# A change to a kernel

A Trainium2 kernel in raw Bass. Each change is traced through the code before it is run; then its result is given, and at the end why.

## The inputs

The reference program's inputs, by name, type and shape:

~~~text
x: float32 [4, 256, 256]
ctx_1024: float32 [4, 256, 128]
g_xattn: float32 [1]
g_ffn: float32 [1]
L0_xattn_in_proj_w: float32 [256, 128]
L0_xattn_conv_w: float32 [256, 4]
L0_xattn_conv_b: float32 [256]
L0_xattn_x_proj_w: float32 [40, 256]
L0_xattn_dt_proj_w: float32 [256, 8]
L0_xattn_dt_proj_b: float32 [256]
L0_xattn_A_log: float32 [256, 16]
L0_xattn_D: float32 [256]
L0_ffn_w_gate: float32 [1024, 256]
L0_ffn_w_up: float32 [1024, 256]
L0_ffn_w_down: float32 [256, 1024]
~~~

## The kernel

This version passes the check below. Parts that the changes do not touch are left out, as marked.

~~~python
import math
from contextlib import ExitStack
import concourse.bass as bass
from concourse import mybir
F32 = mybir.dt.float32
BF16 = mybir.dt.bfloat16
ALU = mybir.AluOpType
ACT = mybir.ActivationFunctionType
AX = mybir.AxisListType
P = 128
B, L, E = 4, 256, 256
DM, DS, DR, DC = 128, 16, 8, 4
I = 1024
HALF = E // P
LC = L // P
# ... lines 16 to 21 stand in the diff
LN_EPS = 1e-5
Q_EPS = 1e-5
# ... lines 24 to 26 left out
DT0 = 96
class Chain:
    def __init__(self, sem, per_batch):
        self.sem, self.per_batch = sem, per_batch
    def begin(self, eng, batch):
        self.eng, self.base, self.count = eng, batch * self.per_batch, 0
        return self
    def __call__(self, ins):
        self.count += 1
        ins.then_inc(self.sem, 1)
        self.eng.wait_ge(self.sem, self.base + self.count)
    def end(self):
        assert self.count == self.per_batch, (self.count, self.per_batch)
def gated_ssm_ffn(nc, x, ctx_1024, g_xattn, g_ffn, in_proj_w, conv_w, conv_b, x_proj_w, dt_proj_w, dt_proj_b,
                  A_log, D, w_gate, w_up, w_down, ident, hadamard, out):
    stack = ExitStack()
    with stack:
        def sb(name, shape, dt=F32):
            return stack.enter_context(nc.sbuf_tensor(name, shape, dt))
        def sem(name):
            return stack.enter_context(nc.semaphore(name))
        xs = sb("xs", [P, B, LC, E])
        ctxs = sb("ctxs", [P, B, LC, DM])
        ctxT = sb("ctxT", [DM, B, L])
        id32 = sb("id32", [P, P])
# ... lines 52 to 54 left out
        inw = sb("inw", [P, HALF, DM])
        inwk = sb("inwk", [P, DC, HALF, DM])
        inwT = sb("inwT", [DM, DC, E])
        xpw = sb("xpw", [DR + 2 * DS, E])
        xpwT = sb("xpwT", [P, HALF, DT0 + DR])
        dtw = sb("dtw", [P, HALF, DT0 + DR])
        dtwT = sb("dtwT", [DT0 + DR, E])
        cw = sb("cw", [P, HALF, DC])
        cb = sb("cb", [P, HALF])
        dtb = sb("dtb", [P, HALF])
        dskip = sb("dskip", [P, HALF])
        alog = sb("alog", [P, HALF, DS])
        aneg = sb("aneg", [P, HALF, DS])
        gates = sb("gates", [P, 2])
        tg = sb("tg", [P, 2])
        onesf = sb("onesf", [P, P])
        eps_c = sb("eps_c", [P, 1])
        one_c = sb("one_c", [P, 1])
        magic_c = sb("magic_c", [P, 1])
        zero_c = sb("zero_c", [P, 1])
        st1 = sb("st1", [P, B * LC, 6])
        mv1 = sb("mv1", [P, B * LC, 2])
        ln1 = sb("ln1", [P, B * LC])
        r1 = sb("r1", [P, B * LC])
        nt1 = sb("nt1", [P, B * LC])
        ve1 = sb("ve1", [P, B * LC])
# ... lines 81 to 83 left out
        conv = sb("conv", [P, HALF, L])
# ... lines 85 to 95 left out
        du = sb("du", [P, 2, HALF, L])
        skip = sb("skip", [P, 2, HALF, L])
        Bs = sb("Bs", [P, RING, NB, L])
        decay = sb("decay", [P, RING, HALF, NB, L])
        drive = sb("drive", [P, RING, HALF, NB, L])
# ... lines 101 to 106 left out
        ln2 = sb("ln2", [P, LC])
        r2 = sb("r2", [P, LC])
# ... lines 109 to 114 stand in the diff
        us = sb("us", [P, LC])
        q = sb("q", [P, LC, E], BF16)
# ... lines 117 to 137 left out
        BC, GP, UP = (stack.enter_context(nc.psum_tensor(n, [P, 2 * 512], F32)) for n in ("BC", "GP", "UP"))
        PB, PC = BC[:, 0:512], BC[:, 512:1024]
        PY = stack.enter_context(nc.psum_tensor("PY", [P, 512], F32))
        X = stack.enter_context(nc.psum_tensor("X", [P, 512], F32))[:]
        bank4, bank5 = GP[:, 0:512], GP[:, 512:1024]
# ... lines 143 to 146 left out
        ld_consts, ld_ctx0, ld_inw, ld_taps, ld_small, ld_ctx, ld_x, ld_had, ld_gate = (
            sem(n) for n in ("ld_consts", "ld_ctx0", "ld_inw", "ld_taps", "ld_small", "ld_ctx", "ld_x", "ld_had",
                             "ld_gate"))
        ld_conv, ld_w = sem("ld_conv"), [sem(f"ld_w{i}") for i in range(3)]
        zeroed, consts, decay_zeroed = sem("zeroed"), sem("consts"), sem("decay_zeroed")
        pe_setup, act_setup, dve_setup = sem("pe_setup"), sem("act_setup"), sem("dve_setup")
        act_gate, dve_aneg, dve_consts = sem("act_gate"), sem("dve_aneg"), sem("dve_consts")
        dve_stat1, act_r1, dve_r1 = sem("dve_stat1"), sem("act_r1"), sem("dve_r1")
        wabs_done, pe_wsum, dve_winv, pool_wt, dve_wq, pe_wT, dve_wT = (
            sem(n) for n in ("wabs_done", "pe_wsum", "dve_winv", "pool_wt", "dve_wq", "pe_wT", "dve_wT"))
        pe_B, act_B, act_decay, pool_drive, dve_scan, pe_C, dve_prod, pe_acc = (
            sem(n) for n in ("pe_B", "act_B", "act_decay", "pool_drive", "dve_scan", "pe_C", "dve_prod", "pe_acc"))
        pe_xin, dve_inwk, act_conv, act_u, pe_xdbl, dve_split, act_dtlo, pe_draw = (
            sem(n) for n in ("pe_xin", "dve_inwk", "act_conv", "act_u", "pe_xdbl", "dve_split", "act_dtlo", "pe_draw"))
        act_spread, act_sp, delta_ready, du_ready, dve_zn, act_sz, pe_szT, act_szT, pe_y, dve_x2 = (
            sem(n) for n in ("act_spread", "act_sp", "delta_ready", "du_ready", "dve_zn", "act_sz", "pe_szT", "act_szT",
                             "pe_y", "dve_x2"))
        dve_stat2, act_r2, dve_q, pe_qT, dve_qT, pe_gate, pe_up, act_sg, dve_mul = (
            sem(n) for n in ("dve_stat2", "act_r2", "dve_q", "pe_qT", "dve_qT", "pe_gate", "pe_up", "act_sg", "dve_mul"))
# ... lines 166 to 172 stand in the diff
        had_built, dve_fold = sem("had_built"), sem("dve_fold")
        dve_once = sem("dve_once")
        act_r2_link = Chain(sem("act_r2_link"), 1)
        act_sp_link = Chain(sem("act_sp_link"), 1)
        pool_stage = sem("pool_stage")
        dve_split_link = Chain(sem("dve_split_link"), 3)
        dve_gs, dve_dq = sem("dve_gs"), sem("dve_dq")
        dve_ln_link = Chain(sem("dve_ln_link"), 11)
        dve_sc_link = Chain(sem("dve_sc_link"), 2)
# ... lines 182 to 193 stand in the diff
                link(ops.tensor_scalar(spm[:], spe[:], 1.0, 1.0, ALU.mult, ALU.add))
                link(ops.tensor_scalar(spm[:], spm[:], 1.0, -1.0, ALU.mult, ALU.add))
                link(ops.tensor_tensor(spm[:], spm[:], spe[:], ALU.subtract))
            if part == 1:
                if n >= 2:
                    eng.wait_ge(act_decay, STEPS * (n - 1))
                link(ops.tensor_tensor(spl[:], spl[:], spm[:], ALU.subtract))
                ops.tensor_tensor(delta[:, n % 2], spl[:], spr[:], ALU.add).then_inc(delta_ready, 1)
# ... lines 202 to 208 stand in the diff
                    last = ops.tensor_scalar(skip[:, n % 2, h], u[:, n % 2, h], dskip[:, h:h + 1], 1.0,
                                             ALU.mult, ALU.mult)
                last.then_inc(skip_ready, 1)
                link.end()
        @block.sync
        def _(sp):
            cr = tiles(ctx_1024)
            sp.dma_start(ctxs[:, 0], cr[:, 0:LC]).then_inc(ld_ctx0, 16)
            sp.dma_start(inw[:], in_proj_w.rearrange("(h p) d -> p h d", p=P)).then_inc(ld_inw, 16)
            sp.dma_start(xpw[:], x_proj_w).then_inc(ld_small, 16)
            sp.wait_ge(zeroed, 1)
            sp.dma_start(dtw[:, :, DT0:DT0 + DR], dt_proj_w.rearrange("(h p) r -> p h r", p=P)).then_inc(ld_small, 16)
# ... lines 221 to 236 left out
        def _(pe):
            def setup():
                pe.wait_ge(ld_consts, 16)
                pe.wait_ge(ld_ctx0, 16)
# ... lines 241 to 261 stand in the diff
                        last = nc.tensor.transpose((PC if at < 512 else PY)[:, at % 512:at % 512 + P], ctxs[:, b, c], id32[:])
                last.then_inc(pe_setup, 1)
            def B_rows(m):
                b, j = divmod(m, STEPS)
                pe.wait_ge(dve_split, b + 1)
                if m >= 1:
                    pe.wait_ge(act_B, m)
                else:
                    pe.wait_ge(act_setup, 4)
# ... lines 271 to 274 left out
            def C_rows(m):
                b, j = divmod(m, STEPS)
                pe.wait_ge(dve_split, b + 1)
# ... lines 278 to 284 stand in the diff
                last.then_inc(pe_C, 1)
            def row_pick(r):
                return sel[:, r:r + 1].to_broadcast([3 * 2 * DS, P])
            def accumulate(g):
                b, j = divmod(g, STEPS)
# ... lines 290 to 300 left out
                if j == STEPS - 1:
                    pe.wait_ge(skip_ready, b + 1)
                    for h in range(HALF):
                        for c in range(LC):
                            last = nc.tensor.matmul(PY[:, E * c + P * h:E * c + P * (h + 1)],
                                                    skip[:, b % 2, h, P * c:P * (c + 1)], id32[:],
                                                    is_transpose=True, start=False, stop=(h == HALF - 1 and c == LC - 1),
# ... lines 308 to 318 stand in the diff
                    pe.wait_ge(dve_qT, n - 2)
                for h in range(HALF):
                    for d in range(DC):
                        last = nc.tensor.matmul(front_bank(n)[:, L * h + d:L * (h + 1)],
                                                inwT[:, DC - 1 - d, P * h:P * (h + 1)], ctxT[:, n, 0:L - d],
                                                start=(d == 0), stop=(d == DC - 1))
                last.then_inc(pe_xin, 1)
            def x_dbl(n):
                pe.wait_ge(act_u, n + 1)
                if n == 0:
                    pe.wait_ge(act_setup, 3)
                if n >= 2:
                    pe.wait_ge(act_conv, n - 1)
                if n >= 4:
                    pe.wait_ge(dve_out, LC * (n - 3))
                for h in range(HALF):
                    last = nc.tensor.matmul(front_bank(n)[0:DT0 + DR, 0:L], xpwT[:, h, :], u[:, n % 2, h, :],
                                            start=(h == 0), stop=(h == HALF - 1))
# ... lines 337 to 347 stand in the diff
                pe.wait_ge(act_sz, k + 1)
                if k >= 1 and k + 1 < B:
                    pe.wait_ge(act_spread, k + 2)
                if k + 1 == B:
                    pe.wait_ge(dve_out, LC * (k - 2))
                for h in range(HALF):
                    for c in range(LC):
                        last = nc.tensor.transpose((bank5 if k == 0 else X)[:, E * c + P * h:E * c + P * (h + 1)],
                                                   sz[:, h, P * c:P * (c + 1)], id32[:])
                last.then_inc(pe_szT, 1)
            def tokens_T(f):
                pe.wait_ge(dve_q, f + 1)
                if f + 1 < B:
                    pe.wait_ge(act_szT, f + 2)
                else:
                    pe.wait_ge(dve_out, LC * (f - 1))
                for c in range(LC):
                    for h in range(HALF):
                        last = nc.tensor.transpose(X.bitcast(BF16)[:, L * h + P * c:L * h + P * (c + 1)],
                                                   q[:, c, P * h:P * (h + 1)], id16[:])
                last.then_inc(pe_qT, 1)
            def gate(f, t):
                pe.wait_ge(dve_qT, f + 1)
                if f == 0 and t == 0:
                    pe.wait_ge(dve_wT, 6)
                    pe.wait_ge(act_spread, 2)
                    pe.wait_ge(act_szT, 1)
                elif t == 0 and f < B - 1:
                    pe.wait_ge(dve_out, LC * (f - 1) + 1)
                elif t == 0:
                    pe.wait_ge(act_tp, LC * f)
                elif 0 < f < B - 1:
                    pe.wait_ge(act_tq, LC * f)
                elif f == B - 1:
                    pe.wait_ge(act_tq, LC * f - 1)
                tokens_by(f, t, wgT, pe_gate)
            def up(f, t):
                pe.wait_ge(act_sg, LC * f + t + 1)
                tokens_by(f, t, wuT, pe_up)
# ... lines 387 to 393 left out
            def inter_T(f, t):
                if f < B - 1:
                    pe.wait_ge(pool_fold, LC * f + t + 1)
                else:
                    pe.wait_ge(dve_fold, FOLDS * (t + 1))
                if t == 1:
                    pe.wait_ge(act_tp, LC * f + 1)
                src = inter if f < B - 1 else fold
                for a in range(NI):
                    last = nc.tensor.transpose(GP[:, P * a:P * (a + 1)], src[:, t, P * a:P * (a + 1)], id32[:])
                last.then_inc(pe_tp, 1)
            def hadamard_mm(f, t):
# ... lines 406 to 419 left out
                dst = transform_bank(f, t)
# ... lines 421 to 429 left out
            def q2_T(f, t):
# ... lines 431 to 447 left out
            def down(f, t):
                pe.wait_ge(dve_q2T, LC * f + t + 1)
                for a in range(NI):
                    last = nc.tensor.matmul(down_bank(f, t)[:, 0:E], q2T[:, t, a, :], wdT[:, a, :],
                                            start=(a == 0), stop=(a == NI - 1))
                last.then_inc(pe_dn, 1)
            def weight_sum():
                pe.wait_ge(wabs_done, 3)
                pe.wait_ge(act_setup, 2)
                nc.tensor.matmul(bank7[:, 0:3], onesf[:], wsum[:], start=True, stop=True).then_inc(pe_wsum, 1)
            def weight_T(i):
# ... lines 459 to 465 left out
                for k in range(8):
# ... lines 467 to 469 left out
                        a, oh = 4 * part + k // 2, k % 2
                        blk = wq[:, m].rearrange("p (o a c) -> p o a c", o=HALF, a=NI)[:, oh, a, :]
# ... lines 472 to 478 stand in the diff
            B_rows(0)
            setup_late()
            B_rows(1)
            in_proj(1)
            C_rows(0)
            for m in range(2, AHEAD):
                B_rows(m)
            for k in range(B):
                p, f, n = k - 2, k - 1, k + 2
                old, new, front = p >= 0, f >= 0, n < B
                for s in range(STEPS):
# ... lines 490 to 527 stand in the diff
                        if front:
                            dt_proj(n)
                        if new:
                            inter_T(f, 0)
# ... lines 532 to 543 stand in the diff
            hadamard_mm(p, 1)
            tokens_T(f)
            gate(f, 0)
            gate(f, 1)
            q2_T(p, 0)
# ... lines 549 to 556 left out
            for t in range(LC):
                q2_T(f, t)
                down(f, t)
        @block.scalar
        def _(act):
# ... lines 562 to 578 stand in the diff
                act.wait_ge(delta_ready, b + 1)
                if m >= RING:
                    act.wait_ge(dve_scan, m - RING + 1)
                for h in range(HALF):
                    for n in range(NB):
                        last = nc.scalar.activation(decay[:, m % RING, h, n, 1:L], delta[:, b % 2, h, 1:L], ACT.Exp,
                                                    bias=zero_c[:], scale=aneg[:, h, NB * j + n:NB * j + n + 1])
# ... lines 586 to 598 stand in the diff
                    last.then_inc(act_u, 1)
                else:
                    act.wait_ge(act_conv, n - 1)
                    act.wait_ge(pe_xdbl, n - 1)
                    act.wait_ge(skip_ready, n - 1)
                    nc.scalar.activation(u[:, n % 2], conv[:], ACT.Silu, bias=zero_c[:]).then_inc(act_u, 1)
            def silu_z(n):
# ... lines 606 to 608 left out
                nc.scalar.activation(sz[:], zn[:], ACT.Silu, bias=zero_c[:]).then_inc(act_sz, 1)
            def dt_rows(n):
                act.wait_ge(pe_xdbl, n + 1)
                nc.scalar.copy(dtlo[DT0:DT0 + DR, :], front_bank(n)[DT0:DT0 + DR, 0:L]).then_inc(act_dtlo, 1)
            def softplus(n):
                link = act_sp_link.begin(act, n)
                act.wait_ge(pe_draw, n + 1)
# ... lines 616 to 622 stand in the diff
                act.wait_ge(act_spread, n + 1)
                link(nc.scalar.activation(spe[:], spa[:], ACT.Exp, bias=zero_c[:], scale=-1.0))
                nc.scalar.activation(spl[:], spe[:], ACT.Ln, bias=one_c[:]).then_inc(act_sp, 1)
                link.end()
            def gate_out(k):
# ... lines 628 to 630 left out
                nc.scalar.activation(szT[:], (bank5 if k == 0 else X).rearrange("p (c e) -> p c e", c=LC), ACT.Copy,
                                     scale=tg[:, 0:1]).then_inc(act_szT, 1)
            def rstd2(f):
# ... lines 634 to 636 left out
                nc.scalar.activation(r2[:], ln2[:], ACT.Exp, bias=zero_c[:], scale=-0.5).then_inc(act_r2, 1)
                link.end()
            def silu_gate(f, t):
                act.wait_ge(pe_gate, LC * f + t + 1)
                act.wait_ge(dve_gs, f + 1)
                nc.scalar.activation(sg[:, t], (GP, UP)[t][:], ACT.Silu, bias=zero_c[:], scale=gs[:, t:t + 1]).then_inc(act_sg, 1)
            def inter_out(f, t):
                act.wait_ge(pe_tp, LC * f + t + 1)
                nc.scalar.copy(hT[:, t].rearrange("p a c -> p (a c)"), GP[:]).then_inc(act_tp, 1)
# ... lines 646 to 651 left out
            def weight_abs(m):
                act.wait_ge(ld_w[m], 16)
                if m == 2:
                    act.wait_ge(wabs_done, 1)
                nc.scalar.activation(wabs, wnat[:, m], ACT.Abs, bias=zero_c[:],
                                     accum_out=wsum[:, m:m + 1]).then_inc(wabs_done, 1)
            def for_silu():
                nc.scalar.preload_act_table_set("silu_and_others")
            def for_exp():
# ... lines 661 to 674 stand in the diff
            act.wait_ge(pe_setup, 4)
# ... lines 676 to 694 stand in the diff
            for k in range(B):
                p, f, n = k - 2, k - 1, k + 2
# ... lines 697 to 707 stand in the diff
                    if s == 0:
                        if new:
# ... lines 710 to 715 left out
                    if s == 1:
                        if k >= 1:
                            gate_out(k)
                        if old:
# ... lines 720 to 727 stand in the diff
                    if s == 3:
                        if front:
                            conv_out(n)
                        if old:
                            quant_down(p, 1)
                    if s == 4:
                        if new or k + 1 < B:
# ... lines 735 to 754 stand in the diff
            quant_down(p, 0)
            for_silu()
            quant_down(p, 1)
            silu_gate(f, 0)
# ... lines 759 to 764 left out
        def _(pool):
            def drives(m):
                b, j = divmod(m, STEPS)
                pool.wait_ge(act_B, m + 1)
                pool.wait_ge(du_ready, b + 1)
                if m >= RING:
                    pool.wait_ge(dve_scan, m - RING + 1)
# ... lines 772 to 775 left out
                last.then_inc(pool_drive, 1)
            def fold_tile(f, t, stage):
                if stage == 0:
                    pool.wait_ge(dve_mul, LC * f + t + 1)
                    src, dst, done, gap = inter, fold, pool_stage, 4
                else:
                    pool.wait_ge(pool_stage, LC * f + t + 1)
                    src, dst, done, gap = fold, inter, pool_fold, 2
                src, dst = (v[:, t].rearrange("p (g s w) -> p g s w", s=2, w=gap * P) for v in (src, dst))
                nc.gpsimd.tensor_tensor(dst[:, :, 0, :], src[:, :, 0, :], src[:, :, 1, :], ALU.add)
                nc.gpsimd.tensor_tensor(dst[:, :, 1, :], src[:, :, 0, :], src[:, :, 1, :], ALU.subtract).then_inc(done, 1)
# ... lines 787 to 791 left out
            def build_hadamard():
                pool.wait_ge(ld_had, 16)
                pool.wait_ge(dve_wq, 3)
                v = had2.rearrange("p j i c -> p (j i) c")
# ... lines 796 to 801 stand in the diff
            nc.gpsimd.memset(onesf[:], 1.0)
            nc.gpsimd.memset(magic_c[:], MAGIC).then_inc(consts, 1)
# ... lines 804 to 810 stand in the diff
                for s in range(STEPS):
                    g = STEPS * k + s
                    if g + AHEAD < B * STEPS:
                        drives(g + AHEAD)
# ... lines 815 to 833 left out
        def _(dve):
            once = [0]
            def link_once(ins):
# ... lines 837 to 839 left out
            def newton(link, r, v, tmp):
                link(nc.vector.scalar_tensor_tensor(out=tmp, in0=r, scalar=-0.5, in1=v, op0=ALU.mult, op1=ALU.mult))
                link(nc.vector.tensor_tensor(tmp, tmp, r, ALU.mult))
# ... lines 843 to 854 stand in the diff
                if g >= RING:
                    dve.wait_ge(pe_acc, g - RING + 1)
                nc.vector.tensor_tensor(
                    prod[:, g % RING].rearrange("p h n l -> p h (n l)"),
                    state[:, g % STATES].rearrange("p h n l -> p h (n l)"),
                    PC.unsqueeze(1).to_broadcast([P, HALF, NB * L]), ALU.mult).then_inc(dve_prod, 1)
            def norm_z(n):
                dve.wait_ge(dve_r1, 1)
                if n >= 1:
                    dve.wait_ge(act_sz, n)
                for h in range(HALF):
                    i = HALF * n + h
                    last = nc.vector.tensor_scalar(zn[:, h], xs[:, n, h], mv1[:, i, 0:1], r1[:, i:i + 1],
                                                   ALU.subtract, ALU.mult)
                last.then_inc(dve_zn, 1)
            def split(n):
# ... lines 871 to 873 left out
                src = front_bank(n)[0:3 * k, 0:L]
# ... lines 875 to 878 left out
                nc.vector.tensor_tensor(bc3[2 * k:3 * k, n], res1[2 * k:3 * k], mid[2 * k:3 * k],
                                        ALU.subtract).then_inc(dve_split, 1)
                link.end()
            def residual(f):
                dve.wait_ge(pe_y, f + 1)
                dve.wait_ge(act_szT, f + 1)
                nc.vector.tensor_tensor(yg[:], PY[:].rearrange("p (c e) -> p c e", c=LC), szT[:],
                                        ALU.mult).then_inc(dve_x2, 1)
# ... lines 887 to 924 left out
            def fold_last(t):
                dve.wait_ge(dve_mul, LC * (B - 1) + t + 1)
                for i in range(FOLDS):
                    src, dst = ((inter, fold), (fold, inter))[i % 2]
                    src, dst = (v[:, t].rearrange("p (g s w) -> p g s w", s=2, w=(NI >> (i + 1)) * P) for v in (src, dst))
# ... lines 930 to 934 left out
            def absmax2(f, t):
                link = dve_sc_link.begin(dve, LC * f + t)
                dve.wait_ge(pe_h, LC * f + t + 1)
                a = am2[:, t:t + 1]
                link(nc.vector.tensor_reduce(a, transform_bank(f, t)[:], AX.X, ALU.max, apply_absolute_value=True))
                link(nc.vector.tensor_scalar(a, a, Q_EPS, 1.0 / QB, ALU.max, ALU.mult))
                nc.vector.reciprocal(sc2[:, t:t + 1], a).then_inc(dve_sc, 1)
                nc.vector.tensor_scalar(dq2[:, t:t + 1], a, wdn[:], None, ALU.mult).then_inc(dve_dq, 1)
                link.end()
            def round_down(f, t):
                dve.wait_ge(act_tq, LC * f + t + 1)
                nc.vector.tensor_scalar(q2[:, t], tq, MAGIC + QB - 1, MAGIC, ALU.min, ALU.subtract).then_inc(dve_q2, 1)
            def q2_out(f, t):
                dve.wait_ge(pe_q2T, LC * f + t + 1)
                nc.vector.tensor_scalar(q2T[:, t], q2_bank(f, t).bitcast(BF16).rearrange("p (a c) -> p a c", a=NI),
                                        -QB, None, ALU.max).then_inc(dve_q2T, 1)
            def result(f, t):
                dve.wait_ge(pe_dn, LC * f + t + 1)
                dve.wait_ge(dve_dq, LC * f + t + 1)
                if f >= 1:
                    dve.wait_ge(stored[t], 16 * f)
                nc.vector.scalar_tensor_tensor(out=ot[:, t], in0=down_bank(f, t)[:, 0:E], scalar=dq2[:, t:t + 1],
                                               in1=x2[:, f % 2, t], op0=ALU.mult, op1=ALU.add).then_inc(dve_out, 1)
            def weight_abs(m):
                dve.wait_ge(ld_w[m], 16)
                nc.vector.tensor_reduce(wsum[:, m:m + 1], wnat[:, m], AX.X, ALU.add,
                                        apply_absolute_value=True).then_inc(wabs_done, 1)
# ... lines 962 to 975 left out
            def first_norm():
# ... lines 977 to 982 left out
                last.then_inc(dve_stat1, 1)
                dve.wait_ge(dve_stat1, 1)
# ... lines 985 to 991 left out
            dve.wait_ge(ld_inw, 16)
            dve.wait_ge(ld_taps, 16)
            for k in range(DC):
                for h in range(HALF):
# ... lines 996 to 1001 stand in the diff
            nc.vector.tensor_scalar(aneg[:], aneg[:], -1.0, None, ALU.mult).then_inc(dve_aneg, 1)
            weight_abs(1)
# ... lines 1004 to 1019 stand in the diff
                        residual(f)
                    if s == 6 and new:
                        gate_times_up(f, 1)
                    if old:
                        if s == 1:
# ... lines 1025 to 1034 stand in the diff
                            stats2(f, dve_ln_link.begin(dve, f))
                        if k == 0:
                            weight_abs(2)
                    if s == 1:
                        if new:
                            quant_tokens(f, dve_ln_link)
                        if k == 0:
                            split(1)
# ... lines 1043 to 1055 stand in the diff
                                softplus_tail(1, dve, nc.vector, dve_front_link, part)
# ... lines 1057 to 1069 stand in the diff
                            weight_round(m)
                        for i in ((), (0, 1), (2, 3), (4, 5))[s - 4]:
# ... lines 1072 to 1120 left out
~~~

## The check

Each version is built for the chip and then run in the instruction-level simulator with its race detector on. The run must end, and the outputs must be finite and agree with the reference within bounds. A version can fail by a data race, a semaphore race, a deadlock, NaN or inf, wrong values, a read of memory that it has not written, or a refusal by the build. The simulator fills memory that was never written with NaN and refuses most reads of bytes that still belong to an earlier tile.

## Change 1, to the kernel above

~~~diff
--- before.py
+++ after.py
@@ -16,6 +16,7 @@
 NI = I // P
 NB = 2
 STEPS = DS // NB
+DVE_DRIVES = 2
 AHEAD = 4
 RING = 4
 STATES = 3
@@ -109,6 +110,7 @@
         nt2 = sb("nt2", [P, LC])
         xn = sb("xn", [P, LC, E])
         yg = xn
+        inw0T = xn[:, 0]
         amax = sb("amax", [P, LC])
         ainv = sb("ainv", [P, LC])
         gs = sb("gs", [P, LC])
@@ -166,7 +168,7 @@
         pool_fold, pe_tp, act_tp, pe_h, dve_sc, act_tq, dve_q2, pe_q2T, dve_q2T, pe_dn, dve_out = (
             sem(n) for n in ("pool_fold", "pe_tp", "act_tp", "pe_h", "dve_sc", "act_tq", "dve_q2", "pe_q2T", "dve_q2T",
                              "pe_dn", "dve_out"))
-        skip_ready = sem("skip_ready")
+        skip_ready, act_tap, dve_conv, dve_drive = (sem(n) for n in ("skip_ready", "act_tap", "dve_conv", "dve_drive"))
         stored = [sem(f"stored_{t}") for t in range(LC)]
         pool_front_link = Chain(sem("pool_front_link"), 4)
         dve_front_link = Chain(sem("dve_front_link"), 4)
@@ -182,12 +184,16 @@
         block = stack.enter_context(nc.Block())
         def front_bank(n):
             return bank4 if n < 2 else X
+        def dt_bank(n):
+            return bank5 if n == 0 else front_bank(n)
         def transform_bank(f, t):
             return BC if (f, t) in ((B - 2, 1), (B - 1, 0)) else UP
         def q2_bank(f, t):
             return (bank4 if t == 0 else X) if f < B - 2 else (X if (f, t) == (B - 1, 1) else PY[:])
         def down_bank(f, t):
             return bank5 if f < B - 2 and t == 0 else q2_bank(f, t)
+        def drives_before(m):
+            return m - DVE_DRIVES
         def softplus_tail(n, eng, ops, link, part):
             if part == 0:
                 eng.wait_ge(act_sp, n + 1)
@@ -202,7 +208,7 @@
             if part == 2:
                 if n >= 2:
                     eng.wait_ge(pe_y, n - 1)
-                    eng.wait_ge(pool_drive, STEPS * (n - 1))
+                    eng.wait_ge(pool_drive, drives_before(STEPS * (n - 1)))
                 eng.wait_ge(delta_ready, n + 1)
                 ops.tensor_tensor(du[:, n % 2], delta[:, n % 2], u[:, n % 2], ALU.mult).then_inc(du_ready, 1)
                 for h in range(HALF):
@@ -241,21 +247,33 @@
                 for c in range(LC):
                     last = nc.tensor.transpose(bank4[:, P * c:P * (c + 1)], ctxs[:, 0, c], id32[:])
                 last.then_inc(pe_setup, 1)
+                pe.wait_ge(ld_inw, 16)
+                for h in range(HALF):
+                    last = nc.tensor.transpose(bank5[:, P * h:P * (h + 1)], inw[:, h], id32[:])
+                last.then_inc(pe_setup, 1)
+            def setup_weights():
+                pe.wait_ge(ld_small, 16 * 2)
+                for h in range(HALF):
+                    last = nc.tensor.transpose(PY[:, P * h:P * h + DR + 2 * DS], xpw[:, P * h:P * (h + 1)],
+                                               id32[0:DR + 2 * DS, 0:DR + 2 * DS])
+                last.then_inc(pe_setup, 1)
+                for h in range(HALF):
+                    last = nc.tensor.transpose(PB[0:DT0 + DR, P * h:P * (h + 1)], dtw[:, h], id32[:])
+                last.then_inc(pe_setup, 1)
                 pe.wait_ge(dve_inwk, 2)
                 for k in range(DC):
                     for h in range(HALF):
                         last = nc.tensor.transpose(UP[:, E * k + P * h:E * k + P * (h + 1)], inwk[:, k, h], id32[:])
                 last.then_inc(pe_setup, 1)
-                pe.wait_ge(ld_small, 16 * 2)
-                for h in range(HALF):
-                    last = nc.tensor.transpose(bank5[:, P * h:P * h + DR + 2 * DS], xpw[:, P * h:P * (h + 1)],
-                                               id32[0:DR + 2 * DS, 0:DR + 2 * DS])
-                last.then_inc(pe_setup, 1)
-                for h in range(HALF):
-                    last = nc.tensor.transpose(PB[0:DT0 + DR, P * h:P * (h + 1)], dtw[:, h], id32[:])
-                last.then_inc(pe_setup, 1)
+            def first_in_proj():
+                pe.wait_ge(act_setup, 2)
+                for h in range(HALF):
+                    last = nc.tensor.matmul(bank4[:, L * h:L * (h + 1)], inw0T[:, P * h:P * (h + 1)], ctxT[:, 0, :],
+                                            start=True, stop=True)
+                last.then_inc(pe_xin, 1)
             def setup_late():
                 pe.wait_ge(ld_ctx, 16)
+                pe.wait_ge(act_setup, 3)
                 for b in range(1, B):
                     for c in range(LC):
                         at = (b - 1) * L + P * c
@@ -278,7 +296,7 @@
                 if m >= 1:
                     pe.wait_ge(dve_prod, m)
                 else:
-                    pe.wait_ge(act_setup, 5)
+                    pe.wait_ge(act_setup, 6)
                 for n in range(NB):
                     last = nc.tensor.matmul(PC[:, L * n:L * (n + 1)], row_pick(DS + NB * j + n), bc3[:, b, :],
                                             start=True, stop=True)
@@ -308,11 +326,10 @@
                                                     skip_group_check=True)
                     last.then_inc(pe_y, 1)
             def in_proj(n):
-                if n == 0:
-                    pe.wait_ge(act_setup, 2)
-                elif n == 1:
-                    pe.wait_ge(act_setup, 5)
-                    pe.wait_ge(act_spread, n)
+                if n == 1:
+                    pe.wait_ge(act_setup, 6)
+                    pe.wait_ge(dve_split, n)
+                    pe.wait_ge(act_dtlo, n)
                 elif n == 2:
                     pass
                 else:
@@ -337,11 +354,12 @@
                 last.then_inc(pe_xdbl, 1)
             def dt_proj(n):
                 pe.wait_ge(act_dtlo, n + 1)
-                pe.wait_ge(dve_split, n + 1)
                 if n == 0:
                     pe.wait_ge(act_setup, 4)
-                for h in range(HALF):
-                    last = nc.tensor.matmul(front_bank(n)[:, L * h:L * (h + 1)], dtwT[DT0:DT0 + DR, P * h:P * (h + 1)],
+                else:
+                    pe.wait_ge(dve_split, n + 1)
+                for h in range(HALF):
+                    last = nc.tensor.matmul(dt_bank(n)[:, L * h:L * (h + 1)], dtwT[DT0:DT0 + DR, P * h:P * (h + 1)],
                                             dtlo[DT0:DT0 + DR, :], start=True, stop=True)
                 last.then_inc(pe_draw, 1)
             def gate_T(k):
@@ -472,7 +490,8 @@
                     last = nc.tensor.transpose(bk[:, P * k:P * (k + 1)], blk, id16[:])
                 last.then_inc(pe_wT, 1)
             setup()
-            in_proj(0)
+            first_in_proj()
+            setup_weights()
             pe.wait_ge(dve_consts, 1)
             x_dbl(0)
             dt_proj(0)
@@ -490,38 +509,41 @@
                     g = STEPS * k + s
                     if g + AHEAD < B * STEPS:
                         B_rows(g + AHEAD)
+                    if s == 1 and k >= 1:
+                        gate_T(k)
+                    if s == 2 and new:
+                        tokens_T(f)
+                    if s == 3 and old:
+                        q2_T(p, 0)
+                    if s == 4 and old:
+                        down(p, 0)
+                    if s == 5 and old:
+                        q2_T(p, 1)
+                    if s == 6 and old:
+                        down(p, 1)
+                    if g + 1 < B * STEPS:
+                        C_rows(g + 1)
+                    accumulate(g)
                     if s == 0 and old:
                         hadamard_mm(p, 0)
-                    if s == 1:
-                        if k >= 1:
-                            gate_T(k)
-                        if old:
-                            inter_T(p, 1)
-                        if k == 0:
-                            x_dbl(1)
+                        inter_T(p, 1)
+                    if s == 1 and k == 0:
+                        x_dbl(1)
                     if s == 2:
-                        if new:
-                            tokens_T(f)
                         if old:
                             hadamard_mm(p, 1)
-                            q2_T(p, 0)
                         if k == 0:
                             dt_proj(1)
                             weight_sum()
                             gate_T(0)
-                    if s == 3:
-                        if old:
-                            down(p, 0)
-                        if front:
-                            in_proj(n)
-                    if s == 4:
-                        if new:
-                            gate(f, 0)
-                            gate(f, 1)
-                        if old:
-                            q2_T(p, 1)
-                    if s == 5 and old:
-                        down(p, 1)
+                    if s == 3 and front:
+                        in_proj(n)
+                    if s == 4 and new:
+                        gate(f, 0)
+                        gate(f, 1)
+                    if s == 5 and new:
+                        up(f, 0)
+                        up(f, 1)
                     if s == 6 and front:
                         x_dbl(n)
                     if s == 7:
@@ -532,12 +554,6 @@
                     if k == 0 and s >= 4:
                         for i in ((0, 1), (2,), (3, 4), (5,))[s - 4]:
                             weight_T(i)
-                    if g + 1 < B * STEPS:
-                        C_rows(g + 1)
-                    accumulate(g)
-                    if s == 5 and new:
-                        up(f, 0)
-                        up(f, 1)
             p, f = B - 2, B - 1
             hadamard_mm(p, 0)
             inter_T(p, 1)
@@ -562,17 +578,12 @@
             def setup_loads():
                 act.dma_start(id32[:], ident).then_inc(ld_consts, 16)
                 act.dma_start(cw[:], conv_w.rearrange("(h p) k -> p h k", p=P)).then_inc(ld_taps, 16)
-            def small_loads():
-                for dst, src in ((cb, conv_b), (dtb, dt_proj_b), (dskip, D)):
-                    with nc.allow_non_contiguous_dma(reason="one value per partition"):
-                        act.dma_start(dst[:], src.rearrange("(h p) -> p h", p=P)).then_inc(ld_conv, 16)
-                act.dma_start(alog[:], A_log.rearrange("(h p) n -> p h n", p=P)).then_inc(ld_gate, 16)
-                act.dma_start(gates[:, 0:1], g_xattn.partition_broadcast(P)).then_inc(ld_gate, 16)
-                act.dma_start(gates[:, 1:2], g_ffn.partition_broadcast(P)).then_inc(ld_gate, 16)
             def copy_B(m):
                 act.wait_ge(pe_B, m + 1)
-                if m >= RING:
-                    act.wait_ge(pool_drive, m - RING + 1)
+                if RING <= m < RING + DVE_DRIVES:
+                    act.wait_ge(dve_drive, m - RING + 1)
+                elif m >= RING:
+                    act.wait_ge(pool_drive, drives_before(m - RING + 1))
                 nc.scalar.copy(Bs[:, m % RING], PB.rearrange("p (n l) -> p n l", n=NB)).then_inc(act_B, 1)
             def decays(m):
                 b, j = divmod(m, STEPS)
@@ -586,13 +597,12 @@
                 last.then_inc(act_decay, 1)
             def conv_out(n):
                 act.wait_ge(pe_xin, n + 1)
-                if n >= 3:
-                    act.wait_ge(act_u, n)
+                act.wait_ge(act_u, n)
                 for h in range(HALF):
                     last = nc.scalar.activation(conv[:, h, :], X[:, L * h:L * (h + 1)], ACT.Identity, bias=cb[:, h:h + 1])
                 last.then_inc(act_conv, 1)
             def silu_u(n):
-                if n < 2:
+                if n == 1:
                     act.wait_ge(pe_xin, n + 1)
                     for h in range(HALF):
                         last = nc.scalar.activation(u[:, n, h], bank4[:, L * h:L * (h + 1)], ACT.Silu, bias=cb[:, h:h + 1])
@@ -616,7 +626,7 @@
                 if n >= 1:
                     act.wait_ge(delta_ready, n)
                 for h in range(HALF):
-                    v = front_bank(n)[:, L * h:L * (h + 1)]
+                    v = dt_bank(n)[:, L * h:L * (h + 1)]
                     nc.scalar.activation(spr[:, h], v, ACT.Relu, bias=dtb[:, h:h + 1])
                     last = nc.scalar.activation(spa[:, h], v, ACT.Abs, bias=dtb[:, h:h + 1])
                 last.then_inc(act_spread, 1)
@@ -661,14 +671,19 @@
                 nc.scalar.preload_act_table_set("natural_log_exp_and_others")
             setup_loads()
             for_silu()
-            small_loads()
             act.wait_ge(consts, 1)
             act.wait_ge(pe_setup, 1)
             nc.scalar.copy(ctxT[:, 0], bank4[:, 0:L]).then_inc(act_setup, 1)
             act.wait_ge(pe_setup, 2)
-            nc.scalar.copy(inwT[:].rearrange("p k e -> p (k e)"), UP[:]).then_inc(act_setup, 1)
+            nc.scalar.copy(inw0T, bank5[:, 0:E]).then_inc(act_setup, 1)
+            act.wait_ge(ld_taps, 16)
+            act.wait_ge(ld_conv, 16 * 3)
+            act.wait_ge(pe_xin, 1)
+            for h in range(HALF):
+                nc.scalar.activation(conv[:, h], bank4[:, L * h:L * (h + 1)], ACT.Identity, bias=cb[:, h:h + 1],
+                                     scale=cw[:, h, DC - 1:DC]).then_inc(act_tap, 1)
             act.wait_ge(pe_setup, 3)
-            xp = bank5[:, 0:HALF * P].rearrange("p (h k) -> p h k", h=HALF)
+            xp = PY[:, 0:HALF * P].rearrange("p (h k) -> p h k", h=HALF)
             nc.scalar.copy(xpwT[:, :, 0:DT0].rearrange("p h (i k) -> p h i k", i=3),
                            xp[:, :, DR:DR + 2 * DS].unsqueeze(2).to_broadcast([P, HALF, 3, 2 * DS]))
             nc.scalar.copy(xpwT[:, :, DT0:DT0 + DR], xp[:, :, 0:DR]).then_inc(act_setup, 1)
@@ -676,19 +691,25 @@
             nc.scalar.copy(dtwT[DT0:DT0 + DR, :], PB[DT0:DT0 + DR, 0:E]).then_inc(act_setup, 1)
             act.wait_ge(ld_gate, 16 * 3)
             nc.scalar.activation(tg[:], gates[:], ACT.Tanh, bias=zero_c[:]).then_inc(act_gate, 1)
-            act.wait_ge(ld_conv, 16 * 3)
-            silu_u(0)
+            act.wait_ge(dve_conv, 2 * (DC - 1))
+            nc.scalar.activation(u[:, 0], conv[:], ACT.Silu, bias=zero_c[:]).then_inc(act_u, 1)
             for_exp()
             nc.scalar.activation(aneg[:], alog[:], ACT.Exp, bias=zero_c[:]).then_inc(act_gate, 1)
             dt_rows(0)
+            act.wait_ge(pe_setup, 5)
+            nc.scalar.copy(inwT[:].rearrange("p k e -> p (k e)"), UP[:]).then_inc(act_setup, 1)
             softplus(0)
             copy_B(0)
-            act.wait_ge(pe_setup, 5)
+            act.wait_ge(pe_setup, 6)
             nc.scalar.copy(ctxT[:, 1:3], PC.rearrange("p (b l) -> p b l", b=2))
             nc.scalar.copy(ctxT[:, 3], PY[:, 0:L]).then_inc(act_setup, 1)
             act.wait_ge(dve_aneg, 1)
             act.wait_ge(decay_zeroed, 1)
             decays(0)
+            act.wait_ge(dve_stat1, 1)
+            nc.scalar.activation(ln1[:], mv1[:, :, 1], ACT.Ln, bias=eps_c[:]).then_inc(act_r1, 1)
+            act.wait_ge(act_r1, 1)
+            nc.scalar.activation(r1[:], ln1[:], ACT.Exp, bias=zero_c[:], scale=-0.5).then_inc(act_r1, 1)
             for m in range(1, AHEAD):
                 copy_B(m)
                 decays(m)
@@ -697,11 +718,6 @@
                 old, new, front = p >= 0, f >= 0, n < B
                 for s in range(STEPS):
                     g = STEPS * k + s
-                    if k == 0 and s == 0:
-                        act.wait_ge(dve_stat1, 1)
-                        nc.scalar.activation(ln1[:], mv1[:, :, 1], ACT.Ln, bias=eps_c[:]).then_inc(act_r1, 1)
-                        act.wait_ge(act_r1, 1)
-                        nc.scalar.activation(r1[:], ln1[:], ACT.Exp, bias=zero_c[:], scale=-0.5).then_inc(act_r1, 1)
                     if g + AHEAD < B * STEPS:
                         copy_B(g + AHEAD)
                         decays(g + AHEAD)
@@ -720,8 +736,8 @@
                             inter_out(p, 1)
                             quant_down(p, 0)
                         if k == 0:
+                            weight_abs(0)
                             dt_rows(1)
-                            weight_abs(0)
                     if s == 2 and k == 0:
                         softplus(1)
                         gate_out(0)
@@ -735,20 +751,18 @@
                             for_silu()
                         if new:
                             silu_gate(f, 0)
+                            silu_gate(f, 1)
                         if front:
                             silu_u(n)
                         if k + 1 < B:
                             silu_z(k + 1)
-                        if new:
-                            silu_gate(f, 1)
                         for_exp()
-                    if s == 6 and front:
-                        dt_rows(n)
                     if s == 7:
+                        if front:
+                            dt_rows(n)
+                            softplus(n)
                         if new:
                             inter_out(f, 0)
-                        if front:
-                            softplus(n)
             p, f = B - 2, B - 1
             rstd2(f)
             inter_out(p, 1)
@@ -796,6 +810,12 @@
                 nc.gpsimd.tensor_copy(v[:, 0:3], had[:].unsqueeze(1).to_broadcast([P, 3, P]))
                 nc.gpsimd.tensor_scalar(v[:, 3], had[:], -1.0, 1.0, ALU.mult, ALU.mult).then_inc(had_built, 1)
             nc.gpsimd.memset(dtw[:], 0.0).then_inc(zeroed, 1)
+            with nc.allow_non_contiguous_dma(reason="one value per partition"):
+                for dst, src in ((cb, conv_b), (dtb, dt_proj_b), (dskip, D)):
+                    pool.dma_start(dst[:], src.rearrange("(h p) -> p h", p=P)).then_inc(ld_conv, 16)
+            pool.dma_start(gates[:, 0:1], g_xattn.partition_broadcast(P)).then_inc(ld_gate, 16)
+            pool.dma_start(gates[:, 1:2], g_ffn.partition_broadcast(P)).then_inc(ld_gate, 16)
+            pool.dma_start(alog[:], A_log.rearrange("(h p) n -> p h n", p=P)).then_inc(ld_gate, 16)
             nc.gpsimd.memset(zero_c[:], 0.0)
             nc.gpsimd.memset(one_c[:], 1.0)
             nc.gpsimd.memset(eps_c[:], LN_EPS)
@@ -804,7 +824,7 @@
             for r in range(RING):
                 last = nc.gpsimd.memset(decay[:, r, :, :, 0:1], 0.0)
             last.then_inc(decay_zeroed, 1)
-            for m in range(AHEAD):
+            for m in range(DVE_DRIVES, AHEAD):
                 drives(m)
             for k in range(B):
                 p, f, n = k - 2, k - 1, k + 1
@@ -843,12 +863,32 @@
                 return nc.vector.scalar_tensor_tensor(out=r, in0=tmp, scalar=1.5, in1=r, op0=ALU.add, op1=ALU.mult)
             def scan(g):
                 dve.wait_ge(act_decay, g + 1)
-                dve.wait_ge(pool_drive, g + 1)
+                if g < DVE_DRIVES:
+                    dve.wait_ge(dve_drive, g + 1)
+                else:
+                    dve.wait_ge(pool_drive, drives_before(g + 1))
                 if g >= STATES:
                     dve.wait_ge(dve_prod, g - STATES + 1)
                 nc.vector.tensor_tensor_scan(
                     state[:, g % STATES].rearrange("p h n l -> p (h n l)"), decay[:, g % RING].rearrange("p h n l -> p (h n l)"),
                     drive[:, g % RING].rearrange("p h n l -> p (h n l)"), 0.0, ALU.mult, ALU.add).then_inc(dve_scan, 1)
+            def first_conv():
+                for d in range(1, DC):
+                    for h in range(HALF):
+                        if d == 1:
+                            dve.wait_ge(act_tap, h + 1)
+                        else:
+                            dve.wait_ge(dve_conv, HALF * (d - 2) + h + 1)
+                        nc.vector.scalar_tensor_tensor(out=conv[:, h, d:L], in0=bank4[:, L * h:L * (h + 1) - d],
+                                                       scalar=cw[:, h, DC - 1 - d:DC - d], in1=conv[:, h, d:L],
+                                                       op0=ALU.mult, op1=ALU.add).then_inc(dve_conv, 1)
+            def first_drive(m):
+                dve.wait_ge(act_B, m + 1)
+                dve.wait_ge(du_ready, 1)
+                for h in range(HALF):
+                    last = nc.vector.tensor_tensor(drive[:, m, h], du[:, 0, h, :].unsqueeze(1).to_broadcast([P, NB, L]),
+                                                   Bs[:, m], ALU.mult)
+                last.then_inc(dve_drive, 1)
             def times_C(g):
                 dve.wait_ge(dve_scan, g + 1)
                 dve.wait_ge(pe_C, g + 1)
@@ -996,6 +1036,7 @@
                     last = nc.vector.tensor_scalar(inwk[:, k, h], inw[:, h], cw[:, h, k:k + 1], None, ALU.mult)
                 if k % 2 == 1:
                     last.then_inc(dve_inwk, 1)
+            first_conv()
             first_norm()
             split(0)
             dve.wait_ge(act_gate, 2)
@@ -1004,16 +1045,17 @@
             dve_front_link.begin(dve, 0)
             for part in range(3):
                 softplus_tail(0, dve, nc.vector, dve_front_link, part)
+            first_drive(0)
             scan(0)
+            first_drive(1)
+            dve.wait_ge(act_r1, 2)
+            newton(link_once, r1[:], ve1[:], nt1[:]).then_inc(dve_r1, 1)
+            norm_z(0)
             for k in range(B):
                 p, f, n = k - 2, k - 1, k + 2
                 old, new, front = p >= 0, f >= 0, n < B
                 for s in range(STEPS):
                     g = STEPS * k + s
-                    if k == 0 and s == 0:
-                        dve.wait_ge(act_r1, 2)
-                        newton(link_once, r1[:], ve1[:], nt1[:]).then_inc(dve_r1, 1)
-                        norm_z(0)
                     if g + 1 < B * STEPS:
                         scan(g + 1)
                     if s == 0 and new:
@@ -1025,10 +1067,8 @@
                             absmax2(p, 0)
                         if s == 2:
                             round_down(p, 0)
-                        if s == 3:
-                            absmax2(p, 1)
-                        if s == 4:
-                            round_down(p, 1)
+                        if s == 6:
+                            result(p, 1)
                     times_C(g)
                     if s == 0:
                         if new:
@@ -1043,13 +1083,12 @@
                     if s == 2:
                         if new:
                             tokens_out(f)
-                        if old:
-                            q2_out(p, 0)
                         if k == 0:
                             weight_means()
                     if s == 3:
                         if old:
-                            result(p, 0)
+                            q2_out(p, 0)
+                            absmax2(p, 1)
                         if k == 0:
                             dve_front_link.begin(dve, 1)
                             for part in range(3):
@@ -1057,13 +1096,14 @@
                         if k + 1 < B:
                             norm_z(k + 1)
                     if s == 4 and old:
-                        q2_out(p, 1)
+                        result(p, 0)
+                        round_down(p, 1)
                     if s == 5:
+                        if old:
+                            q2_out(p, 1)
                         if new:
                             gate_times_up(f, 0)
-                        if old:
-                            result(p, 1)
-                    if s == 6 and front:
+                    if s == 7 and front:
                         split(n)
                     if k == 0 and s >= 4:
                         for m in ((0, 1), (2,), (), ())[s - 4]:
~~~

### Trace

1. Hunks in order.
   - `DVE_DRIVES = 2`; `inw0T = xn[:, 0]`; semaphores `act_tap`, `dve_conv`, `dve_drive`.
   - `dt_bank(0)` becomes bank5; `drives_before(m)` is m-2, used in the `du` reuse wait.
   - PE setup: `inw` transposes to bank5, `xpw` to PY, `dtw` to PB, taps to UP; `first_in_proj` writes bank4; `setup_late` waits `act_setup` 3; `C_rows(0)` waits 6.
   - `in_proj(1)` and `dt_proj` waits change; the PE loop is reordered around `C_rows`/`accumulate`.
   - ACT: small loads removed, `copy_B` waits split, new tap activations on `conv`, `inwT` copied later, `r1` before the loop, `dt_rows(n)` at s=7, `silu_gate(f, 1)` earlier.
   - Pool: six DMAs added, `drives` starts at m=2.
   - DVE: `first_conv`, `first_drive`, new scan wait, results and `split` moved.

2. Setup counts. PE raises `pe_setup` as ctx 1, inw 2, xpw 3, dtw 4, taps 5, late 6. ACT raises `act_setup` as ctxT 1, inw0T 2, xpwT 3, dtwT 4, inwT 5, late ctxT 6. `first_in_proj` waits 2, so bank4 has been read into ctxT and `inw0T` is written. `setup_late` overwrites PY after 3, once xpwT has been read. `B_rows(0)` overwrites PB after 4. `weight_sum` still waits only 2, yet it follows `in_proj(1)` on PE, which waited for 6. These agree.

3. Does `inw0T` collide with `xn`? It is [128, 256] fp32, inside xn. The printed later writer is `yg` in `residual`, behind `pe_wait`-type evidence: `dve.wait_ge(pe_y, f + 1)`, and that PE work follows `first_in_proj`. Closed for the printed writer; other `xn` writers are left out.

4. Convolution values. The old product put tap `DC - 1 - d` at columns d:L from ctx 0:L-d. `first_conv` reads `bank4[:, L * h:L * (h + 1) - d]` with `cw[:, h, DC - 1 - d:DC - d]` into `conv[:, h, d:L]`: same shift and tap. ACT covers d=0 with scale `cw[:, h, 3:4]` and bias `cb`. `dve_conv` counts d=1: 1, 2; d=2: 3, 4; d=3: 5, 6. Waits for d=2 are 1, 2 and for d=3 are 3, 4, matching the preceding write of the same h. Silu waits 6. Values hold.

5. Who reads bank4 during that, and when? ACT issues:
   `nc.scalar.activation(conv[:, h], bank4[:, L * h:L * (h + 1)], ...).then_inc(act_tap, 1)` for h=0, then h=1, with no wait between. DVE's first trip is d=1, h=0: `dve.wait_ge(act_tap, h + 1)`, value 1. The increment for h=0 releases DVE while ACT still has its h=1 activation. DVE reads bank4 columns 0:255; ACT reads columns 256:512. L*h is 0 or 256 fp32, both within the same 512-word bank, and both operands span partitions 0 to 127, thus all four quadrants.

6. Does anything order those two reads? For h=0 DVE knows only `act_tap` 1. ACT's h=1 activation waits for nothing from DVE; `act.wait_ge(dve_conv, 2 * (DC - 1))` comes after it. No edge joins them either way. The DVE trip for h=1 waits for 2, but the h=0 trip has already started. Disjoint columns do not help: the Trainium skill's PSUM page says ScalarE and VectorE accesses to the same bank and quadrant collide, reads against reads included, even on disjoint columns, and that the hardware does not arbitrate. The overlap is the natural timing, since DVE is released by the completion of h=0 while ACT's h=1 activation follows h=0 with no wait between.

7. Could other bank sharing show the same pattern as harmless? `dt_rows` reads bank partitions from 96 up, while `split` reads `[0:3 * k, 0:L]`; k is left out, so the separation cannot be counted there. The new pair in step 5 has no quadrant separation at all.

8. Front path. `x_dbl(0)` overwrites bank4 after `act_u` 1, hence after all six DVE taps. `dt_proj(0)` writes bank5 after `act_dtlo` 1, with the inw0T copy already done, so dropping its split wait is sound. `in_proj(1)` writes bank4 after `dve_split` 1 and `act_dtlo` 1, the two readers. `gate_T(0)` in bank5 follows `B_rows(1)`, which waited for `act_B` 1, after softplus(0) on ACT.

9. Ring counts. `copy_B(4)` and `(5)` wait `dve_drive` 1 and 2; `copy_B(6)` waits `pool_drive` 6-3-2 = 1, which is drives(2). Scan 2 waits `pool_drive` 1; the last scan, 31, waits 30, of 30 Pool drives. `du` slot reuse at n=2 waits 6, drives 2 to 7, and `pe_y` 1 covers the two DVE ones. Closed.

10. Loads. `ld_conv` and `ld_gate` still total 48 each from Pool; ACT waits both full counts before use, and `dskip` is read only behind `act_sp`. `alog` is covered by `ld_gate` 48.

11. Loop order, k=2, p=0, f=1. round_down(0,0) at s=2; `q2_T(p, 0)` at s=3 before accumulate; `q2_out` after times_C(s=3); `down` at s=4; `result(p, 0)` after times_C(s=4); `gate(f, 0)` waits `dve_out` 1 after accumulate. `q2_T(p, 1)` at s=5 follows round_down at s=4; `down` at s=6 follows q2_out at s=5; `result(p, 1)` at s=6. At k=3 `gate_T` waits `dve_out` 2. No cycle appears. `inter_T(p, 1)` moves to s=0 and waits `pool_fold` 2p+2; the Pool slot that issues that fold is left out, so its freedom from a cycle is not shown.

12. DVE prologue: `first_drive(1)` waits `act_B` 2, `copy_B(1)` follows the `r1` activations, and these need only `dve_stat1`, raised earlier in `first_norm`. No cycle.

13. Weighing. Values, counts and most reorderings close. The one printed pair left unordered is ACT's h=1 tap read against DVE's first tap read in bank4, met early in setup on ordinary timing; the remaining doubt is whether the check counts a read against a read. The forecast is a PSUM bank conflict, with a pass as the alternative.

Verdict before the run: it fails with a data race (chance of passing: 42 in 100).

### Result

The version failed with a data race.

~~~text
PsumBankConflict: PSUM bank conflict (core 0): DVE READ(GP) and the earlier Activation READ(GP) both use PSUM bank 2, partitions 0-31, and nothing orders them: the earlier instruction is Activation instruction #6 and engine DVE is only synchronized with Activation instructions through #5.
Prior Instruction I-1264 : ACT Activation out=[dt.float32@conv_set+256:[[512, 128], [1, 256]]] in=[dt.float32@GP_set+256:[[1024, 128], [1, 256]], dt.float32@cb_set+1:[[2, 128], [1, 1]], dt.float32@cw_set+7:[[8, 128], [1, 1]], 0] func=ActivationFunctionType.Identity  update:S[act_tap]++1
Current Instruction I-2014 : DVE TensorScalarPtr wait:S[act_tap]>=1 out=[dt.float32@conv_set+1:[[512, 128], [1, 255]]] in=[dt.float32@GP_set:[[1024, 128], [1, 255]], dt.float32@cw_set+2:[[8, 128], [1, 1]], dt.float32@conv_set+1:[[512, 128], [1, 255]]] op0=AluOpType.mult reverse0=False op1=AluOpType.add reverse1=False apply_transpose=False is_tensor_scalar_addr=False is_scalar_tensor_tensor=True is_tensor_tensor_scan=False negate_second_output=False  update:S[dve_conv]++1
~~~

## Trying a fix

Steps 5 and 6 found it: instruction I-1264 is ACT's `h=1` tap, I-2014 DVE's first trip, released by `act_tap` 1; bank 2 is `bank4`. A repair can order DVE's first read after both taps; raising that wait to `HALF` leaves ACT untouched.

~~~diff
--- before.py
+++ after.py
@@ -877,5 +877,5 @@
                     for h in range(HALF):
                         if d == 1:
-                            dve.wait_ge(act_tap, h + 1)
+                            dve.wait_ge(act_tap, HALF)
                         else:
                             dve.wait_ge(dve_conv, HALF * (d - 2) + h + 1)
~~~

Both ACT reads of `bank4` now finish before any DVE read, and ACT issues both taps without waiting for `dve_conv`, so the higher wait adds no cycle. `act_tap` reaches exactly 2. The later `x_dbl(0)` write already follows all six DVE reads. The remaining risk is a later conflict that this early stop hid, above all in the reordered loop, where several waits are left out. A pass is somewhat more likely than not. Chance of passing: 72 in 100.

The patched version passed the check.

The run confirms that waiting for both taps removes the conflict and that nothing hidden behind it fails this check; it was not run on a chip. The patch cures the fault and adds no more order than needed: for `h=1` the wait is as before. It gives up only the overlap of DVE's first trip with ACT's second tap, the conflict itself.

## Why change 1 failed

The deciding rule, from the Trainium skill's PSUM page: two engines using one bank and quadrant need an order, even for two reads. Before the change ACT alone read the first product, in `silu_u(0)`; on the printed lines DVE first met `bank4` in `split(0)`, after `x_dbl(0)` had waited for `act_u`. On a chip an overlap raises `PSUM_COLLISION`, and the colliding readers mostly get wrong data.

The trace in hindsight. The forecast was right; steps 5 and 6 decided it, with the exact pair. The result settles step 13's doubt "whether the check counts a read against a read": it does. Step 3 (other `xn` writers), step 7 (`k` in `split`) and step 11 (the Pool slot of the fold behind `inter_T(p, 1)`) rested on left-out lines. Step 11 left a possible cycle open; the patched version keeps `inter_T(p, 1)` at s=0 and ran to the end, so that place does not deadlock. Step 3's "`pe_wait`-type evidence" names no printed semaphore, though the `pe_y` line it quotes is right.

To carry over. When a producer's per-half increments let another engine start on the first half early, check whether both halves lie in one PSUM bank and share a 32-partition quadrant: there even reads by two engines need an order.
